# A change to a kernel

A Trainium2 kernel in Tile for eight cores. Each change is traced through the code before it is run; then its result is given, and at the end why.

## The reference

~~~python
import numpy as np
import jax
import jax.numpy as jnp
def _softmax(x, axis=-1):
    return jax.nn.softmax(x, axis=axis)
def _gelu(x):
    return jax.nn.gelu(x, approximate=True)
def _silu(x):
    return jax.nn.silu(x)
def _sigmoid(x):
    return jax.nn.sigmoid(x)
def _layernorm(x, axis=-1, eps=1e-5):
    m = jnp.mean(x, axis=axis, keepdims=True)
    v = jnp.var(x, axis=axis, keepdims=True)
    return (x - m) / jnp.sqrt(v + eps)
def _scatter_add(tgt, idx, src, axis=0):
    return tgt.at[idx].add(src)
def _segment_sum(src, seg, n):
    return jax.ops.segment_sum(src, seg, n)
kernel_name = 'mk_rec_standalone_d1_rec_572006'
def setup_float32(seed: int = 0):
    np.random.seed(seed)
    _w = jnp.asarray
    def _rec_inputs():
        import jax
        import jax.numpy as jnp
        _rk = jax.random.key(0)
        r_x = -0.000520686 + 1.00062 * jax.random.normal(jax.random.fold_in(_rk, 1), (1024, 512), jnp.float32)
        return r_x
    r_x = _rec_inputs()
    def _L0_rec_setup():
        import jax, jax.numpy as jnp
        import numpy as np
        FEATURE_SIZE = 512
        MODEL_SIZE = 512
        EMBEDDING_SIZE = 64
        BATCH = 4096
        key = jax.random.key(0)
        k_x, k_w, k_lw, k_lb = jax.random.split(key, 4)
        x = jax.random.normal(k_x, (BATCH, FEATURE_SIZE), dtype=jnp.float32)
        weight = jax.random.uniform(k_w, (EMBEDDING_SIZE, FEATURE_SIZE, MODEL_SIZE), dtype=jnp.float32)
        bound = 1.0 / np.sqrt(FEATURE_SIZE)
        lin_w = jax.random.uniform(k_lw, (MODEL_SIZE, FEATURE_SIZE), dtype=jnp.float32, minval=-bound, maxval=bound)
        lin_b = jax.random.uniform(k_lb, (MODEL_SIZE,), dtype=jnp.float32, minval=-bound, maxval=bound)
        return {'x': x, 'weight': weight, 'lin_w': lin_w, 'lin_b': lin_b}
    _L0_rec_all = _L0_rec_setup()
    _L0_rec_in = {k: v for k, v in _L0_rec_all.items() if k in ('weight', 'lin_w', 'lin_b', )}
    del _L0_rec_all
    return {
        "r_x": r_x,
        "L0_rec_weight": _L0_rec_in["weight"],
        "L0_rec_lin_w": _L0_rec_in["lin_w"],
        "L0_rec_lin_b": _L0_rec_in["lin_b"],
    }
def reference_float32(r_x, L0_rec_weight, L0_rec_lin_w, L0_rec_lin_b):
    import jax
    import jax.numpy as jnp
    def _L0_rec_ref(x, weight, lin_w, lin_b):
        import jax, jax.numpy as jnp
        import numpy as np
        FEATURE_SIZE = 512
        MODEL_SIZE = 512
        EMBEDDING_SIZE = 64
        BATCH = 4096
        out_lin = x @ lin_w.T + lin_b
        xv = jnp.einsum('bf,efm->bem', x, weight)
        zp = jnp.einsum('bf,efm->bem', jnp.square(x), jnp.square(weight))
        interaction = 0.5 * jnp.sum(jnp.square(xv) - zp, axis=1)
        return out_lin + interaction
    y = _L0_rec_ref(r_x, L0_rec_weight, L0_rec_lin_w, L0_rec_lin_b)
    return y
def setup_inputs():
    return {k: jnp.asarray(v).astype(jnp.bfloat16) for k, v in setup_float32(0).items()}
def reference(**inputs):
    out = reference_float32(**{k: v.astype(jnp.float32) for k, v in inputs.items()})
    return jax.tree.map(lambda v: v.astype(jnp.bfloat16), out)
~~~

## The kernel

This version passes the check below.

~~~python
from concourse import mybir
from concourse.masks import make_identity
BF = mybir.dt.bfloat16
F32 = mybir.dt.float32
ALU = mybir.AluOpType
ACTF = mybir.ActivationFunctionType
ENG = mybir.EngineType
M = 64
E = 64
NB = 8
EC = 8
NC = E // EC
WP = ((4, 5), (6, 7), (2, 3), (0, 1))
W_READY = (13200, 15100, 17100, 18700, 20300, 21900, 23500, 25100)
def input_shard_spec():
    ax = ("core_a", "core_b", "hbm")
    return {
        "L0_rec_weight": (None, None, ax),
        "L0_rec_lin_w": (ax, None),
        "L0_rec_lin_b": (ax,),
    }
def kernel(tc, ins, outs):
    nc = tc.nc
    x, w, lw, lb = (ins[k] for k in ("r_x", "L0_rec_weight", "L0_rec_lin_w", "L0_rec_lin_b"))
    out = outs[0]
    with (
        tc.sbuf_pool(name="const", bufs=1) as cp,
        tc.sbuf_pool(name="work", bufs=3) as wp,
        tc.sbuf_pool(name="squares", bufs=11) as gp,
        tc.sbuf_pool(name="mid", bufs=6) as mp,
        tc.sbuf_pool(name="sums", bufs=2) as sp,
        tc.sbuf_pool(name="w2", bufs=4) as qp,
        tc.psum_pool(name="ps", bufs=7) as pp,
        tc.psum_pool(name="ps1", bufs=1) as pp1,
    ):
        ident = cp.tile([128, 128], BF, name="ident")
        minus = cp.tile([128, 128], BF, name="minus")
        zt = cp.tile([128, 256], BF, name="zt")
        xball = cp.tile([128, NB, 512], BF, name="xball")
        xb = [xball[:, t] for t in range(NB)]
        tw3 = cp.tile([128, 2, EC, 2, M], BF, name="tw3")
        wt = [cp.tile([128, EC, 4, M], BF, name=f"wt{k}") for k in range(NC)]
        tw = [[cp.tile([128, EC, 2, M], BF, name=f"tw{g}_{i}") for i in range(4)] for g in range(3)]
        tw.append([
            tw3[:, 0] if i == 0 else tw3[:, 1] if i == 1 else xball[:, 2 * i - 4:2 * i - 2].rearrange(
                "p t (e c m) -> p (t e) c m", c=2, m=M
            ) for i in (2, 0, 1, 3)
        ])
        lwn = cp.tile([M, 512], BF, name="lwn")
        lwp = cp.tile([M, 4, 128], BF, name="lwp")
        bias = cp.tile([128, M], BF, name="bias")
        xT = [cp.tile([128, 4, 128], BF, name=f"xT{t}") for t in range(NB)]
        x2T = [cp.tile([128, 4, 128], BF, name=f"x2T{t}") for t in range(NB)]
        sx = [[cp.tile([128, 2, 128], BF, name=f"sx{i}_{j}") for j in range(4)] for i in range(NB // 2)]
        lwT = cp.tile([128, 4, M], BF, name="lwT")
        s2 = cp.tile([128, 4, M], BF, name="s2")
        qsum = cp.tile([128, EC, 4 * M], BF, name="qsum")
        xp = [cp.tile([128, 4, 128], BF, name=f"xp{t}") for t in range(NB // 2)]
        accb = cp.tile([128, 4, M], BF, name="accb")
        r2 = cp.tile([128, NB, M], F32, name="r2")
        res = cp.tile([128, NB, M], BF, name="res")
        every = cp.tile([128, NB, 8, M], BF, name="every")
        lz = pp1.tile([128, NB, M], F32, name="lz")
        tiny = cp.tile([128, 1], F32, name="tiny")
        V = nc.vector
        xv = x.rearrange("(t p) f -> t p f", p=128)
        def load_w(k, a, b):
            nc.sync.dma_start(
                out=wt[k][:, a:b].rearrange("p e c m -> p e (c m)"),
                in_=w[k * EC + a:k * EC + b].rearrange("e (p c) m -> p e (c m)", c=4),
            )
        def load_x(t):
            nc.sync.dma_start(out=xb[t][:], in_=xv[t])
        V.memset(zt[:], 0.0)
        def loads():
            load_x(0)
            load_w(0, 0, 2)
            load_w(0, 2, 4)
            load_x(1)
            load_w(0, 4, 8)
            load_x(2)
            load_w(1, 0, EC)
            load_x(3)
            for k in range(2, NC):
                if k in (5,6,7):
                    load_w(k, 0, 4)
                    load_w(k, 4, EC)
                else:
                    load_w(k, 0, EC)
                if k == 3:
                    nc.sync.dma_start(out=lwn[:], in_=lw[:, :])
                    nc.sync.dma_start(out=bias[:], in_=lb[None, :].to_broadcast([128, M]))
            for t in range(4, NB):
                load_x(t)
        make_identity(nc, ident[:])
        nc.gpsimd.tensor_scalar_mul(minus[:], ident[:], -1.0)
        clk = {"pe": 11800.0, "dve": 11800.0, "act": 11800.0, "pool": 12300.0, "dma": 27300.0}
        chains = []
        later = []
        STEAL = 400.0
        DVE_W = [30000.0]
        room = [450.0]
        LAT = 200.0
        DEP = 127.0
        class Chain:
            def __init__(self, ops, ready, gate, prio):
                self.ops, self.ready, self.gate, self.prio = list(ops), ready, gate, prio
            def one(self):
                eng, cost, fn, *more = self.ops.pop(0)
                start = max(clk[eng], self.ready)
                fn()
                clk[eng] = start + cost
                gap = more[0]() if more else DEP if self.ops and self.ops[0][0] == eng else LAT
                self.ready = clk[eng] + gap
                if not self.ops and self in chains:
                    chains.remove(self)
        def push(ops, ready=None, gate=None, prio=5):
            ch = Chain(ops, clk["pe"] if ready is None else ready, gate, prio)
            chains.append(ch)
            return ch
        def force(ch):
            while ch.ops:
                ch.one()
        def now(eng, run, cost, ready, fn):
            run(ready)
            fn()
            clk[eng] = max(clk[eng], ready) + cost
            return clk[eng]
        def dve_now(cost, ready, fn):
            return now("dve", lambda u: run_chains("dve", u - 150), cost, ready, fn)
        def act_now(cost, ready, fn, slack=0):
            return now("act", lambda u: run_act(u - slack), cost, ready, fn)
        def run_chains(eng, until):
            while True:
                ok = [c for c in chains if c.ops[0][0] == eng and (c.gate is None or c.gate())]
                hit = [c for c in ok if c.ready <= clk[eng]]
                if hit:
                    ch = min(hit, key=lambda c: c.prio)
                elif ok:
                    ch = min(ok, key=lambda c: c.ready)
                if not ok or max(clk[eng], ch.ready) >= until:
                    if until > 1e8 or not spare(eng, until):
                        return
                    continue
                ch.one()
        def spare(eng, until):
            if eng == "pool":
                if any(c.ops[0][0] == eng and c.ready < until + 400 and (c.gate is None or c.gate()) for c in chains):
                    return False
                return until > clk[eng] and (w_half(eng) or xsq_one(eng))
            it = min(later, key=lambda c: c[0]) if later else None
            if it and max(clk["dve"], it[0]) < until - 300 and clk["act"] > max(clk["dve"], it[0]) + STEAL:
                later.remove(it)
                clk["dve"] = max(clk["dve"], it[0]) + 335
                it[1]("dve", clk["dve"])
                return True
            if clk["pe"] < DVE_W[0]:
                return False
            if x2c and max(clk["dve"], x2c[0][1]) < until - 335:
                return xsq_one("dve")
            if clk["dve"] < until - 450:
                return w_half("dve")
            return False
        def run_act(until):
            while True:
                it = min(later, key=lambda c: c[0]) if later else None
                start = max(clk["act"], it[0]) if it else until
                if start < until:
                    later.remove(it)
                    clk["act"] = start + it[2]
                    it[1]("act", clk["act"])
                elif not (until - clk["act"] > room[0] and until < 1e8 and w_half("act")):
                    return
        def tick(dt):
            clk["pe"] += dt
            run_act(clk["pe"])
            run_chains("dve", clk["pe"])
            run_chains("pool", clk["pe"])
            due = 2 * NC * (clk["pe"] - 24000) / 25000
            while halves_left and 2 * NC - len(halves_left) < due:
                cost = {"act": 947, "dve": 602, "pool": 2073}
                if not w_half(min(cost, key=lambda e: max(clk[e], clk["pe"] - 600) + cost[e])):
                    break
            while x2c and NB - len(x2c) < NB * (clk["pe"] - 42000) / 14000 and xsq_one("dve"):
                pass
        def drain():
            while later or chains:
                n = len(later) + sum(len(c.ops) for c in chains)
                run_act(1e9)
                run_chains("dve", 1e9)
                run_chains("pool", 1e9)
                assert n > len(later) + sum(len(c.ops) for c in chains)
        def dma_add(out_ap, in_ap, ns=728):
            def result():
                clk["dma"] = max(clk["dma"], clk["pool"] + 300) + ns
                return clk["dma"] + 1300 - clk["pool"]
            return ("pool", 540, lambda: nc.gpsimd.dma_start(out=out_ap, in_=in_ap, accum_op=ALU.add), result)
        def transpose_x(t):
            ps = pp.tile([128, 512], F32, name="mm")
            pt = ps[:].bitcast(BF)[:, 0:512].rearrange("p (c b) -> p c b", c=4)
            for c in range(4):
                nc.tensor.transpose(pt[:, c], xb[t][:].rearrange("b (p c) -> b c p", c=4)[:, c, :], ident[:])
            if t == 0:
                V.tensor_copy(xT[t][:, 0:2], pt[:, 0:2])
                V.tensor_copy(xT[t][:, 2:4], pt[:, 2:4])
            else:
                dve_now(331, clk["pe"] + LAT, lambda: V.tensor_copy(xT[t][:], pt))
            xsq(t, 12300 if t < 2 else clk["pe"] + 1000)
        def xsq(t, ready):
            x2c.append([t, ready])
        x2c = []
        def xsq_one(eng, always=False):
            start = max(clk[eng], clk["pe"] - 600)
            if not x2c or (start < x2c[0][1] and not always):
                return False
            t, ready = x2c.pop(0)
            (nc.gpsimd if eng == "pool" else V).tensor_mul(x2T[t][:], xT[t][:], xT[t][:])
            clk[eng] = max(start, ready) + (1107 if eng == "pool" else 335)
            return True
        def transpose_x_by_dma(t):
            def f():
                nc.gpsimd.tensor_copy(xp[t - 4][:], xb[t][:].rearrange("b (p c) -> b c p", c=4))
                nc.sync.dma_start_transpose(out=xT[t][:], in_=xp[t - 4][:].rearrange("b c p -> b (c p)"))
            return ("pool", 571, f, lambda: 2600)
        pend = {t: [] for t in range(NB)}
        first = {}
        done = [0] * NB
        def mms(t, k, dst, a=0, b=EC):
            for c in range(4):
                nc.tensor.matmul(dst, xT[t][:, c, :], wt[k][:, a:b, c, :], start=c == 0, stop=c == 3)
        class Group:
            def __init__(self):
                self.tile = gp.tile([128, 4, EC, M], BF, name="g")
                self.given = self.filled = 0
        def slot(t):
            if not pend[t] or pend[t][-1].given == 4:
                pend[t].append(Group())
            g = pend[t][-1]
            g.given += 1
            return g, g.tile[:, g.given - 1]
        def mark(t):
            done[t] += 1
        wanted = set()
        byhand = {}
        seen = {NB - 2: [], NB - 1: []}
        added = {NB - 2: 0, NB - 1: 0}
        def last_tiles(t, ap, ready):
            got = seen[t]
            got.append(ap)
            n = len(got)
            acc = got[0]
            def add(src):
                V.tensor_add(acc, acc, src)
                added[t] += 1
            def add_pool():
                nc.gpsimd.tensor_add(acc, acc, ap)
                added[t] += 1
            if n == 5:
                byhand[f"q{t}"] = push([("dve", 335, lambda: add(ap))], ready + LAT, lambda: False)
                for k in (2, 3, 4):
                    force(byhand[f"p{t}{k}"])
                if f"q{t}" in wanted:
                    byhand[f"q{t}"].one()
            elif n == 6 or t == NB - 1 and n > 1:
                byhand[f"p{t}{n}"] = push([("pool", 1107, add_pool)], ready + LAT, lambda: added[t] == n - 2, 1)
            elif n > 1:
                byhand[f"p{t}{n}"] = push([("dve", 335, lambda: add(ap))], ready + LAT, lambda: added[t] == n - 2, 2)
        def squared(t, place, ready):
            group, ap = place
            if t >= NB - 2:
                last_tiles(t, ap, ready)
                return
            group.filled += 1
            if group.filled < 4:
                return
            g = group.tile
            halve = dma_add(g[:, 0:2], g[:, 2:4])
            if t not in first:
                first[t] = g, push([halve], ready + LAT)
            else:
                g1, ch = first[t]
                s = [None]
                fold = [halve, dma_add(g1[:, 0:2], g[:, 0:2])]
                s[0] = g1[:, 0]
                if t == 5:
                    P = nc.gpsimd
                    fold = [
                        ("pool", 2073, lambda: P.tensor_add(g[:, 0:2], g[:, 0:2], g[:, 2:4])),
                        ("pool", 2073, lambda: P.tensor_add(g1[:, 0:2], g1[:, 0:2], g[:, 0:2])),
                    ]
                    both = [("dve", 335, lambda: V.tensor_add(g1[:, 0], g1[:, 0], g1[:, 1]))]
                else:
                    fold.append(dma_add(g1[:, 0], g1[:, 1], 364))
                if t >= 4:
                    byhand[f"f{t}"] = push((both if t == 5 else []) + final_ops(t, s), max(ready + LAT, ch.ready) + 7000, lambda: False)
                else:
                    fold += final_ops(t, s)
                byhand[f"d{t}"] = push(fold, max(ready + LAT, ch.ready), lambda: not ch.ops, 4 if t < 4 else 0)
        def square(t, src, ready):
            sq = slot(t)
            end = act_now(478, ready, lambda: nc.scalar.activation(sq[1], src, ACTF.Square))
            squared(t, sq, end)
        def std(t, k):
            ps = pp.tile([128, EC, M], F32, name="mm")
            mms(t, k, ps[:])
            square(t, ps[:], clk["pe"] + 1052 + LAT)
        def sums_x(i, eng):
            a1, a2 = xT[2 * i], xT[2 * i + 1]
            S1, S2, S3, S4 = sx[i]
            return [
                (eng[0], eng[1], lambda: eng[2].tensor_sub(S3[:], a1[:, 0:2], a2[:, 0:2])),
                (eng[0], eng[1], lambda: eng[2].tensor_add(S1[:], a2[:, 0:2], a2[:, 2:4])),
                (eng[0], eng[1], lambda: eng[2].tensor_sub(S2[:], S1[:], a1[:, 0:2])),
                (eng[0], eng[1], lambda: eng[2].tensor_sub(S4[:], a1[:, 2:4], S2[:])),
            ]
        DV = ("dve", 202, nc.vector)
        PL = ("pool", 623, nc.gpsimd)
        def sums_w(g, e3=("dve", 602, nc.vector)):
            ka, kb = WP[g]
            T1, T2, T3, T4 = tw[g]
            b1, b2 = wt[ka], wt[kb]
            return [
                ("dve", 602, lambda: V.tensor_sub(T1[:], b2[:, :, 0:2], b1[:, :, 0:2])),
                (e3[0], e3[1], lambda: e3[2].tensor_sub(T3[:], b2[:, :, 2:4], b2[:, :, 0:2])),
                ("dve", 602, lambda: V.tensor_sub(T2[:], b2[:, :, 2:4], T1[:])),
                ("dve", 602, lambda: V.tensor_sub(T4[:], b1[:, :, 2:4], T2[:])),
            ]
        xs, ws = {}, {}
        late = []
        class Unit:
            E = EC
            def __init__(self, i, w):
                self.i, self.w = i, w
                self.t1, self.t2 = 2 * i, 2 * i + 1
                self.b1, self.b2 = (wt[k] for k in WP[w])
                self.S, self.T = sx[i], tw[w]
                self.st = {}
            def need(self, n_s, n_t):
                for ch, left in ((xs[self.i], 4 - n_s), (ws[self.w], 4 - n_t)):
                    while len(ch.ops) > left:
                        ch.one()
                        clk["pe"] = max(clk["pe"], ch.ready)
            def prod(self, nm, lhs, lc, rhs, rc, first):
                if first:
                    self.st[nm] = pp.tile([128, EC, M], F32, name="mm")
                ps = self.st[nm]
                for c in range(2):
                    nc.tensor.matmul(
                        ps[:, 0:self.E], lhs[:, lc + c, :], rhs[:, 0:self.E, rc + c, :],
                        start=first and c == 0, stop=c == 1, skip_group_check=True,
                    )
            def snap(self, nm):
                self.st[nm] = mp.tile([128, EC, M], F32, name="snap")
                E = self.E
                self.st[nm + "t"] = act_now(
                    53 + 425 * E // EC, clk["pe"] + 526 * E // EC + LAT,
                    lambda: nc.scalar.copy(self.st[nm][:, 0:E], self.st["A"][:, 0:E]), 250,
                )
            def place(self, t):
                self.at = slot(t)
                return self.at
            def squared(self, t, at, end):
                squared(t, at, end)
            def combine(self, bk, nm, t):
                E = self.E
                def f():
                    c = mp.tile([128, EC, M], BF, name="cm")
                    end = dve_now(
                        69 + 533 * E // EC, max(self.st[nm + "t"], clk["pe"]) + LAT,
                        lambda: V.tensor_add(c[:, 0:E], self.st[bk][:, 0:E], self.st[nm][:, 0:E]),
                    )
                    sq = self.place(t)
                    def sq_of(eng, e):
                        if eng == "act":
                            nc.scalar.activation(sq[1], c[:, 0:E], ACTF.Square)
                        else:
                            V.tensor_mul(sq[1], c[:, 0:E], c[:, 0:E])
                        self.squared(t, sq, e)
                    later.append([end + LAT, sq_of, 520 * E // EC])
                late.append(f)
            def step(self):
                tick(526 * self.E // EC)
                for f in late:
                    f()
                late.clear()
            def p1(self):
                self.prod("A", xT[self.t1], 0, self.b1, 0, True)
                self.snap("a")
                self.step()
            def p7(self):
                self.need(1, 2)
                self.prod("B", self.S[2], 0, self.T[2], 0, True)
                self.step()
            def p6(self):
                self.need(3, 3)
                self.prod("A", self.S[1], 0, self.T[1], 0, False)
                self.snap("b")
                self.step()
            def p2(self):
                self.prod("C", xT[self.t1], 2, self.b1, 2, True)
                self.step()
            def p5(self):
                self.need(2, 1)
                self.prod("A", self.S[0], 0, self.T[0], 0, False)
                self.snap("u")
                self.step()
            def p3(self):
                self.need(4, 0)
                self.prod("A", self.S[3], 0, self.b2, 2, False)
                sq = self.place(self.t1)
                src = self.st["A"][:, 0:self.E]
                end = act_now(
                    53 + 425 * self.E // EC, clk["pe"] + 526 * self.E // EC + LAT,
                    lambda: nc.scalar.activation(sq[1], src, ACTF.Square),
                )
                self.squared(self.t1, sq, end)
                self.step()
            def p4(self):
                self.need(0, 4)
                self.prod("B", xT[self.t2], 2, self.T[3], 0, False)
                self.combine("B", "b", self.t2)
                self.step()
            def c11(self):
                self.combine("C", "a", self.t1)
            def c22(self):
                self.combine("B", "u", self.t2)
        class Part(Unit):
            E = EC // 2
            def __init__(self, i, w, dst, after):
                super().__init__(i, w)
                self.dst, self.after = dst, after
            def place(self, t):
                a, b = self.dst[t].pop(0)
                return t, a[:, b:b + self.E]
            def squared(self, t, at, end):
                self.after(t, end)
        def run_units(units, order, other={}):
            for word in order.split():
                if word in byhand:
                    if word[0] == "f":
                        assert not byhand["d" + word[1]].ops, word
                    if byhand[word].ops:
                        byhand[word].one()
                    continue
                if word[0] == "q":
                    wanted.add(word)
                    continue
                if word in other:
                    other[word]()
                    continue
                getattr(units[int(word[0])], word[1:])()
        TWO = "0p1 1p1 0p7 1p7 0p6 1p6 0p2 0c11 0p5 1p5 0c22 1p2 1c22 0p3 1c11 1p3 0p4 1p4"
        HEAD = "0p7 1p1 0p6 2p1 1p2 0p5 1c11 2p2 0c22 1p6 2c11 0p3 0p4"
        BODY = "2p6 1p5 1p7 2p5 1c22 2p7 2c22 1p3 1p4 2p3 2p4"
        LAST = (
            "0p1 0p2 0c11 1p1 0p7 0p6 2p1 1p2 0p5 2p2 0c22 1p6 1c11 0p3 2c11 2p6 0p4 "
            "s 1p7 s 1p5 s 2p7 s f5 send 1c22 2p5 f5 f5 1p3 2c22 s 1p4 f4 f5 f4 s 3p1 2p3 3p2 3c11 f4 3p6 out45 2p4 q6 3p7 3p5 3c22 "
            "late p66 q7 plain fin 3p3 3p4 s"
        )
        def block(pairs, order=TWO):
            run_units([Unit(i, w) for i, w in pairs], order)
        halves_left = [(k, j) for k in range(NC) for j in range(2)]
        wq = {}
        w_sum = []
        w_chains = []
        w_prio = [8]
        w_free = [1e9] * NC
        WQ = 4
        def w_half(eng):
            if not halves_left:
                return False
            k, j = halves_left[0]
            start = max(clk[eng], clk["pe"] - 600)
            if start < max(W_READY[k], w_free[k - WQ] if k > WQ else 0):
                return False
            clk[eng] = start
            halves_left.pop(0)
            if j == 0:
                wq[k] = (qsum if k == 0 else qp.tile([128, EC, 4 * M], BF, name="wq")), []
            q, ends = wq[k]
            dst = q[:, 4 * j:4 * j + 4]
            wk = wt[k][:].rearrange("p e c m -> p e (c m)")[:, 4 * j:4 * j + 4]
            if eng == "act":
                nc.scalar.activation(dst, wk, ACTF.Square)
                clk[eng] += 947
            elif eng == "pool":
                nc.gpsimd.tensor_mul(dst, wk, wk)
                clk[eng] += 2073
            else:
                V.tensor_mul(dst, wk, wk)
                clk[eng] += 602
            ends.append(clk[eng])
            if j == 1 and k == 0:
                w_sum.append(max(ends) + LAT)
            elif j == 1:
                op, cost, fn, result = dma_add(qsum[:], q[:], 1456)
                def added_in():
                    gap = result()
                    w_sum.append(clk["pool"] + gap)
                    w_free[k] = clk["pool"] + gap
                    return gap
                n = k
                w_chains.append(push(
                    [(op, cost, fn, added_in)], max(ends) + LAT,
                    lambda: len(w_sum) == n and max(clk["pool"], clk["pe"]) >= w_sum[-1], w_prio[0],
                ))
            return True
        def final_ops(t, s):
            r = {}
            def halves():
                r["h"] = wp.tile([128, 4, M], BF, name="h")
                r["h"] = r["h"][:]
                V.tensor_add(r["h"], s[0][:, 0:4], s[0][:, 4:8])
            def red():
                r["r"] = wp.tile([128, M], F32, name="r")
                V.tensor_reduce(
                    r["r"][:], r["h"].rearrange("p e m -> p m e"), axis=mybir.AxisListType.X, op=ALU.add
                )
            def scale():
                V.scalar_tensor_tensor(
                    out=r2[:, t], in0=r["r"][:], scalar=0.5, in1=bias[:], op0=ALU.mult, op1=ALU.add
                )
                done[t] = 3
            return [("dve", 202, halves), ("dve", 335, red), ("dve", 135, scale)]
        ov = out.rearrange("(t p) n -> p t n", p=128)
        def send(cc, sem, a, b):
            ev = every[:, a:b]
            cc.remote_dma_broadcast_einops(ev, res[:, a:b], remote_sem=sem, repeat="R p t f -> S p t R f")
            cc.wait_inc(sem, 16, acquire=[ev])
            nc.sync.dma_start(out=ov[:, a:b, :], in_=ev.rearrange("p t r m -> p t (r m)"))
        def finish(cc, sem, a, b):
            V.scalar_tensor_tensor(
                out=res[:, a:b], in0=lz[:, a:b], scalar=-0.5, in1=r2[:, a:b], op0=ALU.mult, op1=ALU.add
            )
            send(cc, sem, a, b)
        with tc.manual_schedule(engines={ENG.PE, ENG.Activation, ENG.DVE, ENG.Pool, ENG.SP}):
            loads()
            nc.scalar.activation(tiny[:], zt[:, 0:1], ACTF.Square)
            def warm(n):
                for _ in range(n):
                    nc.tensor.matmul(
                        lz[:].rearrange("p t m -> p (t m)")[:, 0:256], zt[:, 0:128], zt[:], start=True, stop=True
                    )
            warm(9)
            transpose_x(0)
            ps = pp.tile([128, EC, M], F32, name="mm")
            warm(2)
            mms(0, 0, ps[:, 0:2], 0, 2)
            mms(0, 0, ps[:, 2:4], 2, 4)
            transpose_x(1)
            mms(0, 0, ps[:, 4:8], 4, 8)
            clk["pe"] = 13700.0
            square(0, ps[:], clk["pe"] + LAT)
            transpose_x(2)
            ws[3] = push(sums_w(3), 15300, None, 0)
            std(1, 0)
            tick(1150)
            units = [Unit(1, 3), Unit(0, 2), Unit(1, 2)]
            run_units(units, "0p1 0p2 0c11")
            clk["pe"] -= 200
            transpose_x(3)
            xs[1] = push(sums_x(1, PL), None, None, 0)
            std(0, 1)
            tick(900)
            std(1, 1)
            tick(900)
            def lin_by_dma():
                nc.gpsimd.tensor_scalar_mul(lwp[:], lwn[:].rearrange("m (p c) -> m c p", c=4), -2.0)
                nc.sync.dma_start_transpose(out=lwT[:], in_=lwp[:].rearrange("m c p -> m (c p)"))
            ws[2] = push(sums_w(2), 18800, lambda: len(ws[2].ops) > 1 or clk["pe"] > 23000, 1)
            xs[0] = push(sums_x(0, PL), 18000, None, 1)
            ws[0] = push(
                sums_w(0, ("pool", 2073, nc.gpsimd)), 23400, lambda: clk["pe"] > (23400, 24000, 26900, 26900)[4 - len(ws[0].ops)], 1
            )
            ws[1] = push(sums_w(1), 28000, None, 4)
            def plain_block(i):
                room[0] = 900.0
                block([(i, 0), (i, 1)])
                room[0] = 450.0
            def cross(w):
                room[0] = 900.0
                block([(0, w), (1, w)])
                room[0] = 450.0
            run_units(units, HEAD)
            xch = [push([("pool", 571, lin_by_dma)], 27300, None, 1)] + [push([transpose_x_by_dma(t)], 26700 + 100 * t, None, 1) for t in range(4, NB)]
            room[0] = 900.0
            run_units(units, BODY)
            cross(0)
            w_prio[0] = 2
            for ch in w_chains:
                ch.prio = 2
            for ch in xch:
                force(ch)
            for t in range(4, NB):
                xsq(t, clk["pe"])
            xs[2] = push(sums_x(2, DV), clk["pe"] + 1000, None, 4)
            xs[3] = push(sums_x(3, DV), clk["pe"] + 2000, None, 4)
            cross(1)
            room[0] = 900.0
            block([(2, 2), (2, 3)])
            room[0] = 450.0
            with tc.collective(replica_groups=[list(range(8))], shared_outs=[every[:]], sems=4) as cc:
                plain_block(2)
                assert not halves_left, (halves_left, clk, w_free)
                i, t1, t2 = 3, 6, 7
                wsc = push([
                    ("dve", 602, lambda: V.tensor_add(qsum[:, 0:4], qsum[:, 0:4], qsum[:, 4:8])),
                    ("dve", 335, lambda: V.tensor_add(qsum[:, 0:2], qsum[:, 0:2], qsum[:, 2:4])),
                    ("dve", 202, lambda: V.tensor_add(s2[:].rearrange("p c m -> p (c m)"), qsum[:, 0], qsum[:, 1])),
                ], None, lambda: len(w_sum) == NC and clk["dve"] >= w_sum[-1] - 300, 0)
                if True:
                    count = [0]
                    fin = {}
                    def skinny():
                        u = count[0]
                        count[0] += 1
                        dst = fin[u][:, 0:M] if u in fin else lz[:, u]
                        clk["pe"] += 264
                        for c in range(4):
                            nc.tensor.matmul(dst, xT[u][:, c, :], lwT[:, c, :], start=c == 0, stop=False)
                        for c in range(4):
                            nc.tensor.matmul(
                                dst, x2T[u][:, c, :], s2[:, c, :], start=False, stop=c == 3 and u not in fin
                            )
                    def send_part(sem, a, b):
                        assert all(d == 3 for d in done[a:b]), done
                        finish(cc, cc.sems[sem], a, b)
                    def send_first():
                        push([("dve", 290, lambda: send_part(0, 0, 4))], clk["pe"] + 300, lambda: min(done[0:4]) == 3, 0)
                    tail = {t: gp.tile([128, 4, EC, M], BF, name="g")[:, 0:2].rearrange("p a e m -> p (a e) m")
                            for t in (t1, t2)}
                    parts_in = {t1: 0, t2: 0}
                    def part_in(t, end):
                        pass
                    H = EC // 2
                    def mms_last(t, ps, n):
                        for k in (0, 1):
                            a, b = (H, EC) if n is None else (H, EC) if (n == 0 and k == 0) else (H, H + 1) if n == 0 else (H + 1, EC)
                            if n == 1 and k == 0:
                                continue
                            mms(t, k, ps[:, k * H:k * H + b - a] if n is None or n == 0 else ps[:, 0:b - a], a, b)
                    def plain():
                        ps = pp.tile([128, EC, M], F32, name="mm")
                        mms_last(t1, ps, None)
                        dst = tail[t1][:, EC:2 * EC]
                        end = act_now(478, clk["pe"] + 1052 + LAT, lambda: nc.scalar.activation(dst, ps[:], ACTF.Square))
                        tick(1052)
                    def run_late():
                        for fn in late:
                            fn()
                        late.clear()
                    def fins():
                        for t in (t1, t2):
                            fin[t] = pp.tile([128, 512], F32, name="mm")
                    where = {t1: [(tail[t1], 0), (tail[t1], H)], t2: [(tail[t2], 0), (tail[t2], H)]}
                    units = [Unit(3, 2), Unit(3, 0), Unit(3, 1), Part(3, 3, where, part_in)]
                    order = LAST.index("s 1p7")
                    run_units(units, LAST[:order])
                    for ch in [*w_chains, wsc]:
                        force(ch)
                    while x2c:
                        xsq_one("pool", True)
                    run_units(units, LAST[order:], {"s": skinny, "send": lambda: send_part(0, 0, 4), "plain": plain, "fin": fins, "late": run_late, "out45": lambda: send_part(1, 4, 6)})
                    def fin_sum(t, parts):
                        for n, p in enumerate(parts):
                            nc.tensor.matmul(fin[t][:, 0:M], minus[:], p, start=False, stop=n == len(parts) - 1)
                    run_late()
                    drain()
                    assert not chains, [c.ops for c in chains]
                    h6, h7, u6 = (wp.tile([128, 4, M], BF, name=n) for n in ("h6", "h7", "u6"))
                    acc6, acc7 = seen[t1][0], seen[t2][0]
                    V.tensor_add(acc6, acc6, tail[t1][:, EC:2 * EC])
                    V.tensor_add(u6[:], tail[t1][:, 0:H], tail[t1][:, H:EC])
                    V.tensor_add(h6[:], acc6[:, 0:4], acc6[:, 4:8])
                    V.tensor_add(h7[:], tail[t2][:, 0:4], tail[t2][:, 4:8])
                    V.tensor_add(accb[:], acc7[:, 0:4], acc7[:, 4:8])
                    V.tensor_add(h7[:], h7[:], accb[:])
                    for n, (a, b) in enumerate(((0, 5), (5, 8))):
                        ps = pp.tile([128, EC, M], F32, name="mm")
                        mms_last(t2, ps, n)
                        nc.scalar.activation(tail[t2][:, EC + a:EC + b], ps[:, 0:b - a], ACTF.Square)
                    skinny()
                    fin_sum(t1, [u6[:, e] for e in range(4)] + [h6[:, e] for e in range(4)])
                    V.scalar_tensor_tensor(
                        out=res[:, t1], in0=fin[t1][:, 0:M], scalar=-0.5, in1=bias[:], op0=ALU.mult, op1=ALU.add
                    )
                    send(cc, cc.sems[2], t1, t2)
                    last = [tail[t2][:, EC + e] for e in range(EC)]
                    parts = last + [h7[:, e] for e in range(4)]
                    fin_sum(t2, parts)
                    V.scalar_tensor_tensor(
                        out=res[:, t2], in0=fin[t2][:, 0:M], scalar=-0.5, in1=bias[:], op0=ALU.mult, op1=ALU.add
                    )
                    send(cc, cc.sems[3], t2, NB)
~~~

## The check

Each version is built for the chip and then run in the instruction-level simulator with its race detector on. The run must end, and the outputs must be finite and agree with the reference within bounds. A version can fail by a data race, a semaphore race, a deadlock, NaN or inf, wrong values, a read of memory that it has not written, or a refusal by the build. The simulator fills memory that was never written with NaN and refuses most reads of bytes that still belong to an earlier tile. Tile gives a tile its slot at its first write; tiles of one tag take their slots in the order in which the code first writes them, while other ready work may be reordered; a deadlock over slots is found when the kernel is built.

## Change 1, to the kernel above

~~~diff
--- before.py
+++ after.py
@@ -288,11 +288,12 @@
                         ("pool", 2073, lambda: P.tensor_add(g[:, 0:2], g[:, 0:2], g[:, 2:4])),
                         ("pool", 2073, lambda: P.tensor_add(g1[:, 0:2], g1[:, 0:2], g[:, 0:2])),
                     ]
+                if t >= 4:
                     both = [("dve", 335, lambda: V.tensor_add(g1[:, 0], g1[:, 0], g1[:, 1]))]
                 else:
                     fold.append(dma_add(g1[:, 0], g1[:, 1], 364))
                 if t >= 4:
-                    byhand[f"f{t}"] = push((both if t == 5 else []) + final_ops(t, s), max(ready + LAT, ch.ready) + 7000, lambda: False)
+                    byhand[f"f{t}"] = push((both if t == 5 else []) + final_ops(t, s), 0, lambda: False)
                 else:
                     fold += final_ops(t, s)
                 byhand[f"d{t}"] = push(fold, max(ready + LAT, ch.ready), lambda: not ch.ops, 4 if t < 4 else 0)
@@ -442,7 +443,7 @@
                     if byhand[word].ops:
                         byhand[word].one()
                     continue
-                if word[0] == "q":
+                if word[0] in "qp" and word not in other:
                     wanted.add(word)
                     continue
                 if word in other:
@@ -454,8 +455,8 @@
         BODY = "2p6 1p5 1p7 2p5 1c22 2p7 2c22 1p3 1p4 2p3 2p4"
         LAST = (
             "0p1 0p2 0c11 1p1 0p7 0p6 2p1 1p2 0p5 2p2 0c22 1p6 1c11 0p3 2c11 2p6 0p4 "
-            "s 1p7 s 1p5 s 2p7 s f5 send 1c22 2p5 f5 f5 1p3 2c22 s 1p4 f4 f5 f4 s 3p1 2p3 3p2 3c11 f4 3p6 out45 2p4 q6 3p7 3p5 3c22 "
-            "late p66 q7 plain fin 3p3 3p4 s"
+            "s 1p7 s 1p5 s 2p7 s f5 send 1c22 2p5 f5 f5 1p3 2c22 s late f4 1p4 f5 f4 q6 s 3p1 f4 2p3 3p2 3c11 3p6 "
+            "2p4 p74 p66 out45 3p7 3p5 3c22 late q7 plain fin 3p3 s 3p4"
         )
         def block(pairs, order=TWO):
             run_units([Unit(i, w) for i, w in pairs], order)
@@ -672,9 +673,8 @@
                     V.tensor_add(acc6, acc6, tail[t1][:, EC:2 * EC])
                     V.tensor_add(u6[:], tail[t1][:, 0:H], tail[t1][:, H:EC])
                     V.tensor_add(h6[:], acc6[:, 0:4], acc6[:, 4:8])
+                    V.tensor_add(accb[:], acc7[:, 0:4], acc7[:, 4:8])
                     V.tensor_add(h7[:], tail[t2][:, 0:4], tail[t2][:, 4:8])
-                    V.tensor_add(accb[:], acc7[:, 0:4], acc7[:, 4:8])
-                    V.tensor_add(h7[:], h7[:], accb[:])
                     for n, (a, b) in enumerate(((0, 5), (5, 8))):
                         ps = pp.tile([128, EC, M], F32, name="mm")
                         mms_last(t2, ps, n)
@@ -686,7 +686,7 @@
                     )
                     send(cc, cc.sems[2], t1, t2)
                     last = [tail[t2][:, EC + e] for e in range(EC)]
-                    parts = last + [h7[:, e] for e in range(4)]
+                    parts = last[:5] + [accb[:, e] for e in range(4)] + last[5:] + [h7[:, e] for e in range(4)]
                     fin_sum(t2, parts)
                     V.scalar_tensor_tensor(
                         out=res[:, t2], in0=fin[t2][:, 0:M], scalar=-0.5, in1=bias[:], op0=ALU.mult, op1=ALU.add
~~~

### Trace

1. The hunks in order.
 - `squared`: a new `if t >= 4:` now heads the `both = ...` line, and the `else` with `fold.append(dma_add(g1[:, 0], g1[:, 1], 364))` attaches to it. This touches the "g" tiles of t = 4 and 5.
 - The `f{t}` chain: ready becomes 0. Its op list keeps `(both if t == 5 else [])`.
 - `run_units`: words starting with q or p that are unknown and not in `other` go into `wanted`.
 - `LAST`: moves `late`, `f4`, `q6`, `out45` and `s`, and adds `p74`.
 - Tail: `accb` is no longer added into `h7`; `parts` for t2 grows by the four `accb` slices.

2. Hunk 1, run by hand. Each of t = 0..5 receives eight squares, in two groups of four slots.
 - First group: `first[t] = g, push([halve], ...)` gives g1[:, 0:2] += g1[:, 2:4].
 - Second group: `fold = [halve, dma_add(g1[:, 0:2], g[:, 0:2])]` leaves the sum in two slots, g1[:, 0] and g1[:, 1].
 - For t = 0..3, t >= 4 is false, so the `else` appends the add of g1[:, 1] into g1[:, 0]. Complete.
 - For t = 5, fold is the two Pool adds, `both` is defined, and `both if t == 5` puts that add first in f5. Complete.
 - For t = 4, the old code took the `else` and appended the add. Now `both` is defined and the `else` is not taken.

3. Is `both` used for t = 4 anywhere? The only user is `push((both if t == 5 else []) + final_ops(t, s), 0, lambda: False)`, which yields `[]` for t = 4. So f4 is halves, red, scale, and `halves` reads `s[0][:, 0:4]` and `s[0][:, 4:8]` with s[0] = g1[:, 0] alone. Slot g1[:, 1], carrying four of the eight squares, never enters r2[:, 4].

4. Does the word list agree with that? `LAST` has f4 three times and f5 four times. Three ops for f4 are exactly halves, red and scale, so no hidden fourth op supplies the add. The scale op sets `done[4] = 3`, so `out45`'s assert on `done` passes and the half sum is sent.

5. Could something stop earlier at f4? `assert not byhand["d" + word[1]].ops` needs d4 issued. d4 now has two DMA ops instead of three, and t = 4's squares come from units before `LAST`, though some wait in `later`. Whether the clock model empties d4 before the earlier f4 word depends on simulated times that are impractical to total here; a shorter chain helps. The ready value 0 only affects `start = max(clk[eng], self.ready)`, and the gate is always False, so f chains still move only by hand.

6. The words p74, p66, q6, q7. If p74 is not yet in `byhand`, it lands in `wanted`, which only the `f"q{t}" in wanted` test reads, so it does nothing. If present, `one()` issues it without its gate; additions into acc commute, and at n == 5 `force(byhand[f"p{t}{k}"])` flushes 2, 3 and 4. q6 ahead of the fifth square is run at the push. p66 and p76 then meet `added[t] == 4`, or p66 is issued by its word. `plain` begins with p but is in `other`, so it still runs. `drain()` can finish.

7. Moved `late` and `s`. The first `late` follows 2c22, whose B (2p7) and u (2p5) exist; 2p4 accumulates into B later, so the read precedes it in program order. The second follows 3c22, with 3p7 and 3p5 done. The `s` count is four, then one after 2c22, one after q6 (tiles 4 and 5, both before out45), then one after `fin` for tile 6, with `fin[6]` allocated. The last `skinny()` is tile 7. This closes.

8. Tail. `accb` is written from acc7 after `drain()` and before `fin_sum(t2, parts)`. It is a bf16 SBUF tile, and `rhs` slices are [128, 64], as for h7. The sum is 5 + 4 + 3 + 4 = 16 slices, stop on the last; total unchanged. Accumulation into fin[7] stays in its own bank after the `start` in skinny.

9. Size of the loss. The weights are uniform in [0, 1], so each xv has variance near 512/3, about 170, and 64 of them squared and halved give about 5,500. Dropping 32 of the 64 loses about 2,700 on average in rows 512 to 639 of every column, while the zp term subtracts all 64. That is the size of the result itself. The data read are finite and written, so there is no NaN or unwritten read.

10. Weighing: the lost fold of g1[:, 1] for t = 4 is certain on every schedule. The d4 assert in step 5 is a lesser possibility at build. The forecast is finite but wrong values in the fifth batch tile.

Verdict before the run: it gives wrong values (chance of passing: 3 in 100).

### Result

The version gave wrong values.

~~~text
AssertionError: relative error 2.175585e-01 > 2e-2
assert 0.2175584797319311 < 0.02
~~~

## Trying a fix

Step 3 found it: `both if t == 5` leaves g1[:, 1] out of r2[:, 4], so rows 512 to 639 give the 0.21756 against 0.02. f4 needs `both`, hence a fourth `f4` before `out45`; restoring the DMA add would lengthen d4 before its assert.

~~~diff
--- before.py
+++ after.py
@@ -294,5 +294,5 @@
                     fold.append(dma_add(g1[:, 0], g1[:, 1], 364))
                 if t >= 4:
-                    byhand[f"f{t}"] = push((both if t == 5 else []) + final_ops(t, s), 0, lambda: False)
+                    byhand[f"f{t}"] = push(both + final_ops(t, s), 0, lambda: False)
                 else:
                     fold += final_ops(t, s)
@@ -456,5 +456,5 @@
         LAST = (
             "0p1 0p2 0c11 1p1 0p7 0p6 2p1 1p2 0p5 2p2 0c22 1p6 1c11 0p3 2c11 2p6 0p4 "
-            "s 1p7 s 1p5 s 2p7 s f5 send 1c22 2p5 f5 f5 1p3 2c22 s late f4 1p4 f5 f4 q6 s 3p1 f4 2p3 3p2 3c11 3p6 "
+            "s 1p7 s 1p5 s 2p7 s f5 send 1c22 2p5 f5 f5 1p3 2c22 s late f4 1p4 f5 f4 q6 s 3p1 f4 f4 2p3 3p2 3c11 3p6 "
             "2p4 p74 p66 out45 3p7 3p5 3c22 late q7 plain fin 3p3 s 3p4"
         )
~~~

The four f4 words now issue the slot add, halves, red and scale, so `done[4]` is 3 before `out45` and all eight squares count. The first f4 stays where the d4 assert already held. The extra 335 on clk["dve"] may move later modelled choices and so the order of slots, a small risk. The size of the error fits this one loss, and nothing else in the tail drops a term. Chance of passing: 91 in 100.

The patched version passed the check.

The run confirms that the patched sum is within the bounds, that the build accepts the order with four `f4` words, and that the d4 assert still holds; the patched version was not run on a chip. The patch cures the fault and keeps the vector-engine add that the change set up for t = 4. It gives up nothing of the change. Pairing the `else` with `if t == 5:` again would be another place. Neither hunk was run alone.

## Why change 1 failed

The deciding rule comes from the code: an `else` belongs to the nearest `if` of its indentation, and a list of operations that is built but never pushed adds nothing. Before the change the `else` paired with `if t == 5:`, which protected t = 4. `done[4] = 3` is set by the scale operation whether or not the slots were folded, so no assert guards the sum. A chip would execute the same incomplete sum, so it too would be wrong (not run).

The trace in hindsight. No step that decides the verdict was overturned. Step 1's list for `LAST` is inexact: `p66` moves too, and one `late` is added while the old one stays after `3c22`; neither bears on the fault. Steps 2 and 3 decided it. Recounted for the failing version: three f4 words and four f5 words, four squares in `g1[:, 1]`, seven `s` words giving tiles 0 to 6, and 5 + 4 + 3 + 4 = 16 slices all hold. The patched version has four f4 words for four operations.

Step 5 left open whether d4 is issued before the first f4, because the clock totals were not formed. The first result settles this: the run reached the output comparison, so `assert not byhand["d" + word[1]].ops` held. In the patched version d4 keeps its two operations and the first f4 its place, and the assert held again.

Reaching the comparison also means that `drain()` ended and `assert not chains` held, as step 6 says. The failing result did not separately test the values argued in steps 6 to 8. The passing run compares them all within the bounds, and no second fault showed.

To carry over. When an `if` is inserted above an existing `else`, list for each tile index which branch it now takes. Then confirm that every partial sum a removed branch used to fold is still read by some later operation.
